# A change to a kernel

A Trainium2 kernel in Tile. Each change is traced through the code before it is run; then its result is given, and at the end why.

## The inputs

From the reference program:

~~~python
kernel_name = 'mk_flamingo_gated_d1_seqx_r8_ee8ec2'
~~~

The reference program's inputs, by name, type and shape:

~~~text
x: float32 [32, 128, 128]
ctx_1024: float32 [32, 128, 128]
g_xattn: float32 [1]
g_ffn: float32 [1]
L0_xattn_Wqkv: float32 [128, 384]
L0_xattn_bqkv: float32 [384]
L0_xattn_Wqkv_aux: float32 [128, 384]
L0_xattn_bqkv_aux: float32 [384]
L0_xattn_Wo: float32 [128, 128]
L0_xattn_bo: float32 [128]
L0_xattn_g: float32 [16]
L0_ffn_gate_w: float32 [64, 128]
L0_ffn_gate_bias: float32 [64]
L0_ffn_We_gate: float32 [64, 128, 64]
L0_ffn_We_up: float32 [64, 128, 64]
L0_ffn_We_down: float32 [64, 64, 128]
L0_ffn_Ws_gate: float32 [128, 64]
L0_ffn_Ws_up: float32 [128, 64]
L0_ffn_Ws_down: float32 [64, 128]
~~~

## The kernel

This version passes the check below.

~~~python
import math
from contextlib import ExitStack
import concourse.bass as bass
import concourse.tile as tile
from concourse import mybir
from concourse.bass import IndirectOffsetOnAxis, ds, ts
from concourse.masks import make_identity
from concourse._compat import with_exitstack
F32 = mybir.dt.float32
I32 = mybir.dt.int32
U32 = mybir.dt.uint32
AF = mybir.ActivationFunctionType
ALU = mybir.AluOpType
AX = mybir.AxisListType
PSUM = bass.MemoryType.PSUM
P = 128
H = 16
DH = 8
SLOT = 32
MX = 2 * DH
BG = 4
E = 64
F = 64
NPAIR = E // 2
PQ = 2
ROUNDS = (3, 3)
QT = 4
NG, TG, TOPK = 8, 4, 8
ROUTE_SCALE = 2.5
BIG = 3.0e38
EPS = 1e-5
ROUND = 12582912.0
AFTER = mybir.DependencyInfo(mybir.DependencyClass.Sync, mybir.DependencyReason.DATA)
@with_exitstack
def gated_block_kernel(
    ctx: ExitStack,
    tc: tile.TileContext,
    x: bass.AP,
    ctx_1024: bass.AP,
    g_xattn: bass.AP,
    g_ffn: bass.AP,
    Wqkv: bass.AP,
    bqkv: bass.AP,
    Wqkv_aux: bass.AP,
    bqkv_aux: bass.AP,
    Wo: bass.AP,
    bo: bass.AP,
    g_head: bass.AP,
    gate_w: bass.AP,
    gate_bias: bass.AP,
    We_gate: bass.AP,
    We_up: bass.AP,
    We_down: bass.AP,
    Ws_gate: bass.AP,
    Ws_up: bass.AP,
    Ws_down: bass.AP,
    out: bass.AP,
):
    nc = tc.nc
    B, S, D = x.shape
    NBLK = B // BG
    TB = BG * S
    const = ctx.enter_context(tc.tile_pool(name="const", bufs=1))
    keep = ctx.enter_context(tc.tile_pool(name="keep", bufs=1))
    dram = ctx.enter_context(tc.tile_pool(name="dram", bufs=1, space=bass.MemoryType.DRAM))
    ictx = ExitStack()
    init = ictx.enter_context(tc.tile_pool(name="init", bufs=1))
    x_sb = []
    for bg in range(NBLK):
        t = keep.tile([P, BG, D], F32, tag=f"x{bg}", name=f"x{bg}")
        x_sb.append(t)
        nc.sync.dma_start(out=t, in_=x[bg * BG : (bg + 1) * BG].rearrange("b t d -> t b d"))
    wqkv_sb = const.tile([P, 3 * D], F32, name="wqkv_sb")
    nc.scalar.dma_start(out=wqkv_sb, in_=Wqkv)
    wqkva_sb = const.tile([P, 3 * D], F32, name="wqkva_sb")
    nc.scalar.dma_start(out=wqkva_sb, in_=Wqkv_aux)
    wo_sb = const.tile([P, D], F32, name="wo_sb")
    for r in range(2):
        for g in range(4):
            p0, h0 = r * 64 + g * MX, g * SLOT + r * MX
            nc.scalar.dma_start(out=wo_sb[p0 : p0 + MX, :], in_=Wo[h0 : h0 + MX, :])
    gw_sb = init.tile([E, D], F32, name="gw_sb")
    nc.scalar.dma_start(out=gw_sb, in_=gate_w)
    brow = init.tile([1, 2, 3 * D], F32, name="brow")
    nc.scalar.dma_start(out=brow[:, 0, :], in_=bqkv.unsqueeze(0))
    nc.scalar.dma_start(out=brow[:, 1, :], in_=bqkv_aux.unsqueeze(0))
    def load_rows(src, n, name, pool=const):
        t = pool.tile([P, n], F32, name=name)
        nc.scalar.dma_start(out=t, in_=src.partition_broadcast(P))
        return t
    gx = load_rows(g_xattn, 1, "gx", init)
    gf = load_rows(g_ffn, 1, "gf", init)
    gh = load_rows(g_head, H, "gh", init)
    bv_bc = load_rows(bqkv[2 * D : 3 * D], D, "bv_bc", init)
    bva_bc = load_rows(bqkv_aux[2 * D : 3 * D], D, "bva_bc", init)
    bo_bc = load_rows(bo, D, "bo_bc", init)
    gb_bc = load_rows(gate_bias, E, "gb_bc")
    wgu_sb = keep.tile([P, 2, E, F], F32, name="wgu_sb")
    wsgu_sb = keep.tile([P, 2, F], F32, name="wsgu_sb")
    wsd_sb = keep.tile([F, D], F32, name="wsd_sb")
    def load_expert_weights(step):
        e0, e1 = step * E // NBLK, (step + 1) * E // NBLK
        for n, w in enumerate((We_gate, We_up)):
            nc.sync.dma_start(
                out=wgu_sb[:, n, e0:e1, :], in_=w[e0:e1].rearrange("e d f -> d e f")
            )
        if step == 0:
            nc.sync.dma_start(out=wsgu_sb[:, 0, :], in_=Ws_gate)
            nc.sync.dma_start(out=wsgu_sb[:, 1, :], in_=Ws_up)
            nc.sync.dma_start(out=wsd_sb, in_=Ws_down)
    NT = [-(-(n * TB * TOPK // P + E - 1) // QT) * QT for n in ROUNDS]
    xslot = [dram.tile([n * P, D], F32, tag=f"xs{c}", name=f"xslot{c}") for c, n in enumerate(NT)]
    yslot = [dram.tile([n * P, D], F32, tag=f"ys{c}", name=f"yslot{c}") for c, n in enumerate(NT)]
    NSP = sum(ROUNDS)
    zero = keep.tile([P, 8 * D], F32, name="zero")
    nc.gpsimd.memset(zero, 0.0)
    def clear_slots():
        for c, n in enumerate(NT):
            rows = xslot[c].rearrange("(a p r) d -> a p (r d)", p=P, r=8)
            for a in range(n // 8):
                nc.sync.dma_start(out=rows[a], in_=zero)
                yield
    ident = const.tile([P, P], F32, name="ident")
    make_identity(nc, ident)
    one = init.tile([1, 1], F32, name="one")
    nc.gpsimd.memset(one, 1.0)
    eps_t = const.tile([P, 1], F32, name="eps_t")
    nc.gpsimd.memset(eps_t, EPS)
    mhalf = const.tile([P, BG], F32, name="mhalf")
    nc.gpsimd.memset(mhalf, -0.5)
    lower = const.tile([P, NG, NG], F32, name="lower")
    nc.gpsimd.memset(lower, 1.0)
    nc.gpsimd.affine_select(
        out=lower,
        in_=lower,
        compare_op=ALU.is_gt,
        fill=0.0,
        base=0,
        pattern=[[1, NG], [-1, NG]],
        channel_multiplier=0,
    )
    ones = const.tile([P, P], F32, name="ones")
    nc.gpsimd.memset(ones, 1.0)
    before = const.tile([P, P], F32, name="before")
    nc.gpsimd.affine_select(
        out=before,
        in_=ones,
        compare_op=ALU.is_gt,
        fill=0.0,
        base=0,
        pattern=[[1, P]],
        channel_multiplier=-1,
    )
    number = const.tile([P, E], F32, name="number")
    nc.gpsimd.iota(
        number, [[1, E]], base=0, channel_multiplier=0, allow_small_or_imprecise_dtypes=True
    )
    tcol = const.tile([P, 2], F32, name="tcol")
    nc.gpsimd.iota(
        tcol, [[P, 2]], base=0, channel_multiplier=1, allow_small_or_imprecise_dtypes=True
    )
    tgx = const.tile([P, 1], F32, name="tgx")
    nc.scalar.activation(tgx, gx, AF.Tanh)
    tgf = const.tile([P, 1], F32, name="tgf")
    nc.scalar.activation(tgf, gf, AF.Tanh)
    gcoef = init.tile([P, 2, H], F32, name="gcoef")
    nc.scalar.activation(gcoef[:, 1, :], gh, AF.Sigmoid)
    nc.vector.tensor_scalar(gcoef[:, 0, :], gcoef[:, 1, :], -1.0, 1.0, ALU.mult, ALU.add)
    wv_sb = const.tile([P, 2, D], F32, name="wv_sb")
    for kind, w in enumerate((wqkv_sb, wqkva_sb)):
        nc.vector.tensor_tensor(
            wv_sb[:, kind].rearrange("p (h e) -> p h e", e=DH),
            w[:, 2 * D : 3 * D].rearrange("p (h e) -> p h e", e=DH),
            gcoef[:, kind, :].unsqueeze(2).to_broadcast([P, H, DH]),
            ALU.mult,
        )
    nc.vector.tensor_scalar(wo_sb, wo_sb, tgx, None, ALU.mult)
    cv = init.tile([P, 2, 2, 4, MX], F32, name="cv")
    for kind, bias in enumerate((bv_bc, bva_bc)):
        for r in range(2):
            nc.vector.tensor_tensor(
                cv[:, kind, r].rearrange("p g (j e) -> p g j e", e=DH),
                bias.rearrange("p (g r j e) -> p r g j e", r=2, j=2, e=DH)[:, r],
                gcoef[:, kind, :]
                .rearrange("p (g r j) -> p r g j", r=2, j=2)[:, r]
                .unsqueeze(3)
                .to_broadcast([P, 4, 2, DH]),
                ALU.mult,
            )
    cvs = init.tile([P, D], F32, name="cvs")
    nc.vector.tensor_tensor(
        cvs,
        cv[:, 0].rearrange("p r g e -> p (r g e)"),
        cv[:, 1].rearrange("p r g e -> p (r g e)"),
        ALU.add,
    )
    wpad = const.tile([P, 3, 2, 4, SLOT], F32, name="wpad")
    nc.gpsimd.memset(wpad, 0.0)
    bpad = init.tile([1, 3, 2, 4, SLOT], F32, name="bpad")
    nc.gpsimd.memset(bpad, 0.0)
    nc.gpsimd.memset(bpad[:, 1:3, :, :, MX : MX + 1], 1.0)
    for n, (w, br, off) in enumerate(((wqkv_sb, 0, 0), (wqkv_sb, 0, D), (wqkva_sb, 1, D))):
        nc.vector.tensor_copy(
            wpad[:, n, :, :, 0:MX],
            w[:, off : off + D].rearrange("p (g r e) -> p r g e", r=2, e=MX),
        )
        nc.vector.tensor_copy(
            bpad[:, n, :, :, 0:MX],
            brow[:, br, off : off + D].rearrange("p (g r e) -> p r g e", r=2, e=MX),
        )
    blk = init.tile([P, H, DH], F32, name="blk")
    nc.gpsimd.memset(blk, 1.0)
    for base, step, mult in ((0, -DH, 1), (DH - 1, DH, -1)):
        nc.gpsimd.affine_select(
            out=blk,
            in_=blk,
            compare_op=ALU.is_ge,
            fill=0.0,
            base=base,
            pattern=[[step, H], [0, DH]],
            channel_multiplier=mult,
        )
    mask = const.tile([P, 4], F32, name="mask")
    nc.vector.tensor_reduce(
        mask, blk[:, :, 0].rearrange("p (g j) -> p j g", j=4), AX.X, ALU.add
    )
    bcol = const.tile([P, 3, 2], F32, name="bcol")
    gwT = const.tile([P, E], F32, name="gwT")
    tgbo = const.tile([P, D], F32, name="tgbo")
    with tc.tile_pool(name="ps_init", bufs=1, space=PSUM) as psi:
        bps = psi.tile([P, 6], F32, name="bps")
        for n in range(3):
            for r in range(2):
                nc.tensor.matmul(
                    bps[:, n * 2 + r : n * 2 + r + 1],
                    bpad[:, n, r].rearrange("p g e -> p (g e)"),
                    one,
                    start=True,
                    stop=True,
                )
        nc.vector.tensor_copy(bcol.rearrange("p n r -> p (n r)"), bps)
        gps = psi.tile([P, E], F32, name="gps")
        nc.tensor.transpose(gps, gw_sb, ident[:E, :E])
        nc.vector.tensor_copy(gwT, gps)
        cps = psi.tile([P, D], F32, name="cps")
        nc.tensor.transpose(cps, cvs, ident)
        cvT = init.tile([P, D], F32, name="cvT")
        nc.vector.tensor_copy(cvT, cps)
        bops = psi.tile([P, D], F32, name="bops")
        nc.tensor.matmul(bops, cvT, wo_sb, start=True, stop=True)
        nc.vector.scalar_tensor_tensor(tgbo, bo_bc, tgx, bops, ALU.mult, ALU.add)
    ictx.close()
    def ln_stats(pool, src, mv):
        st = pool.tile([P, nc.vector.BN_STATS_DIM], F32, tag="bnst", name="bnst", bufs=4)
        nc.vector.bn_stats(st, src)
        nc.vector.bn_aggr(mv, st)
    def norm_scales(mv, rs, pool):
        nc.gpsimd.tensor_scalar(rs, mv[:, :, 1], EPS, None, ALU.add)
        nc.gpsimd.tensor_tensor(rs, rs, mhalf, ALU.pow)
        mr = pool.tile([P, BG], F32, tag="mr", name="mr")
        nc.vector.scalar_tensor_tensor(mr, mv[:, :, 0], -1.0, rs, ALU.mult, ALU.mult)
        return mr
    mv2 = [keep.tile([P, BG, 2], F32, tag=f"mv2_{i}", name=f"mv2_{i}") for i in range(NBLK)]
    xT = {t: keep.tile([P, TB], F32, tag=f"xT{t}", name=f"xT{t}") for t in range(NSP, NBLK)}
    xT_dram = [dram.tile([P, TB], F32, tag=f"xd{t}", name=f"xT_dram{t}") for t in range(NSP)]
    w_dram = {
        t: dram.tile([E, TB], F32, tag=f"wd{t}", name=f"w_dram{t}") for t in range(NSP, NBLK)
    }
    place, table, state = [], [], []
    for c, n in enumerate(ROUNDS):
        place.append(keep.tile([P, n * BG, TOPK], U32, name=f"place{c}"))
        table.append(keep.tile([1, 2, P], I32, name=f"table{c}"))
        state.append(
            {
                k: keep.tile([P, w], F32, tag=f"st_{k}", name=f"{k}{c}")
                for k, w in (("cnt", E), ("tiles", E), ("off", E), ("used", 1), ("owner", 2 * E))
            }
        )
    key_dram = [dram.tile([P, 2, BG, E], F32, tag=f"kd{t}", name=f"key_dram{t}") for t in range(NSP)]
    tops = [keep.tile([P, BG, TOPK], F32, tag=f"tops{t}", name=f"tops{t}") for t in range(NSP)]
    scatters = [[] for _ in ROUNDS]
    V = nc.vector
    def route(t, rt, bank):
        def new(shape, tag):
            return rt.tile([P, *shape], F32, tag=tag, name=f"{tag}_{t}")
        rs = new([BG], "rs2")
        mr = norm_scales(mv2[t], rs, rt)
        xn = rt.tile([P, BG, D], F32, tag="xn2", name=f"xn2_{t}", bufs=2)
        yield
        for i in range(BG):
            nc.scalar.activation(
                xn[:, i, :],
                x_sb[t][:, i, :],
                AF.Identity,
                scale=rs[:, i : i + 1],
                bias=mr[:, i : i + 1],
            )
        yield
        tp = bank(f"xtp{t}")
        for i in range(BG):
            nc.tensor.transpose(tp[:, ts(i, P)], xn[:, i, :], ident)
        xt = xT[t] if t >= NSP else new([TB], "xt")
        nc.scalar.copy(xt, tp)
        if t < NSP:
            nc.sync.dma_start(out=xT_dram[t], in_=xt)
        yield
        lg = bank(f"lg{t}")
        for i in range(BG):
            nc.tensor.matmul(lg[:, ts(i, E)], xt[:, ts(i, P)], gwT, start=True, stop=True)
        s = new([BG, E], "sc")
        sf = s.rearrange("p t e -> p (t e)")
        nc.scalar.activation(sf, lg[:, 0 : BG * E], AF.Exp, scale=-1.0)
        V.tensor_scalar(sf, sf, 1.0, None, ALU.add)
        V.reciprocal(sf, sf)
        yield
        sb = new([BG, E], "sb")
        V.tensor_tensor(sb, s, gb_bc.unsqueeze(1).to_broadcast([P, BG, E]), ALU.add)
        v = sb.rearrange("p t (g m) -> p (t g) m", g=NG)
        G = BG * NG
        hi, lo = new([G, 4], "hi4"), new([G, 4], "lo4")
        V.tensor_tensor(hi, v[:, :, 0:4], v[:, :, 4:8], ALU.max)
        V.tensor_tensor(lo, v[:, :, 0:4], v[:, :, 4:8], ALU.min)
        for m in (2, 1):
            h2, l2, mn = new([G, m], f"hi{m}"), new([G, m], f"lo{m}"), new([G, m], f"mn{m}")
            V.tensor_tensor(mn, hi[:, :, 0:m], hi[:, :, m : 2 * m], ALU.min)
            V.tensor_tensor(l2, lo[:, :, 0:m], lo[:, :, m : 2 * m], ALU.max)
            V.tensor_tensor(h2, hi[:, :, 0:m], hi[:, :, m : 2 * m], ALU.max)
            V.tensor_tensor(l2, l2, mn, ALU.max)
            hi, lo = h2, l2
        gs = new([BG, NG], "gs")
        V.tensor_tensor(gs.rearrange("p t g -> p (t g)"), hi[:, :, 0], lo[:, :, 0], ALU.add)
        yield
        other = gs.unsqueeze(2).to_broadcast([P, BG, NG, NG])
        own = gs.unsqueeze(3).to_broadcast([P, BG, NG, NG])
        gt, eq = new([BG, NG, NG], "gt"), new([BG, NG, NG], "eq")
        V.tensor_tensor(gt, other, own, ALU.is_gt)
        V.tensor_tensor(eq, other, own, ALU.is_equal)
        V.tensor_tensor(eq, eq, lower.unsqueeze(1).to_broadcast([P, BG, NG, NG]), ALU.mult)
        V.tensor_tensor(gt, gt, eq, ALU.add)
        gm = new([G], "gm")
        V.tensor_reduce(gm, gt.rearrange("p t i j -> p (t i) j"), AX.X, ALU.add)
        V.tensor_scalar(gm, gm, float(TG), None, ALU.is_lt)
        pen = new([G], "pen")
        V.tensor_scalar(pen, gm, BIG, -BIG, ALU.mult, ALU.add)
        yield
        mkg = sb.rearrange("p t (g m) -> p (t g) m", g=NG)
        V.tensor_tensor(mkg, v, gm.unsqueeze(2).to_broadcast([P, G, E // NG]), ALU.mult)
        V.tensor_tensor(mkg, mkg, pen.unsqueeze(2).to_broadcast([P, G, E // NG]), ALU.add)
        rp = new([BG, E], "rp")
        for i in range(BG):
            top = rt.tile([P, TOPK], F32, tag="top", name=f"top{t}_{i}", bufs=4)
            V.max(top, sb[:, i, :])
            V.match_replace(rp[:, i, :], top, sb[:, i, :], -3.3e38)
        sel = rp
        V.tensor_tensor(sel, rp, sb, ALU.not_equal)
        yield
        both = new([2, BG, E], "both")
        tw = both[:, 1]
        V.tensor_tensor(tw, sel, s, ALU.mult)
        den = new([BG], "den")
        V.tensor_reduce(den, tw, AX.X, ALU.add)
        V.tensor_scalar(den, den, 1e-20, None, ALU.add)
        V.reciprocal(den, den)
        V.tensor_tensor(tw, tw, den.unsqueeze(2).to_broadcast([P, BG, E]), ALU.mult)
        if t >= NSP:
            V.tensor_scalar(tw, tw, ROUTE_SCALE, None, ALU.mult)
            yield
            wp = bank(f"wp{t}")
            for i in range(BG):
                nc.tensor.transpose(wp[0:E, ts(i, P)], tw[:, i, :], ident)
            wT = rt.tile([E, TB], F32, tag="wT", name=f"wT{t}")
            nc.scalar.copy(wT, wp[0:E, :])
            nc.sync.dma_start(out=w_dram[t], in_=wT)
            return
        c = 0
        while t >= sum(ROUNDS[: c + 1]):
            c += 1
        t0 = sum(ROUNDS[:c])
        st = state[c]
        if t == t0:
            for k in st:
                nc.gpsimd.memset(st[k], 0.0)
        pf = new([BG, E], "pf")
        nc.gpsimd.tensor_copy(pf[:, 0], sel[:, 0])
        for i in range(1, BG):
            nc.gpsimd.tensor_tensor(pf[:, i], pf[:, i - 1], sel[:, i], ALU.add)
        yield
        pp = bank(f"pos{t}")[:, 0 : (BG + 1) * E].rearrange("p (t e) -> p t e", e=E)
        nc.tensor.matmul(pp[:, 0:BG], before, sel, start=True, stop=False)
        nc.tensor.matmul(pp[:, 1:BG], ones, pf[:, 0 : BG - 1], start=False, stop=True)
        nc.tensor.matmul(pp[:, BG], ones, pf[:, BG - 1], start=True, stop=True)
        nxt, up, more = new([E], "nxt"), new([E], "up"), new([E], "more")
        V.tensor_tensor(nxt, pp[:, BG], st["cnt"], ALU.add)
        V.tensor_scalar(up, nxt, 1.0 / P, 0.5 - 0.5 / P, ALU.mult, ALU.add)
        V.tensor_scalar(up, up, ROUND, None, ALU.add)
        V.tensor_scalar(up, up, ROUND, None, ALU.subtract)
        V.tensor_tensor(more, up, st["tiles"], ALU.subtract)
        end, base = new([E], "end"), new([E], "base")
        V.tensor_tensor_scan(end, ones[:, 0:E], more, st["used"], ALU.mult, ALU.add)
        V.tensor_tensor(base, end, more, ALU.subtract)
        offn, thr, shift, diff = (new([E], k) for k in ("offn", "thr", "shift", "diff"))
        V.tensor_tensor(offn, base, st["tiles"], ALU.subtract)
        V.tensor_scalar(offn, offn, float(P), None, ALU.mult)
        V.scalar_tensor_tensor(thr, st["tiles"], float(P), st["cnt"], ALU.mult, ALU.subtract)
        V.tensor_tensor(shift, st["cnt"], offn, ALU.add)
        V.tensor_tensor(diff, st["off"], offn, ALU.subtract)
        def every(a):
            return a.unsqueeze(1).to_broadcast([P, BG, E])
        key, low = both[:, 0], new([BG, E], "low")
        V.tensor_tensor(low, pp[:, 0:BG], every(thr), ALU.is_lt)
        V.tensor_tensor(key, pp[:, 0:BG], every(shift), ALU.add)
        yield
        V.tensor_tensor(low, low, every(diff), ALU.mult)
        V.tensor_tensor(key, key, low, ALU.add)
        V.scalar_tensor_tensor(key, key, 1.0, sel, ALU.add, ALU.mult)
        for i in range(BG):
            V.max(tops[t][:, i, :], key[:, i, :])
        nc.sync.dma_start(out=key_dram[t], in_=both)
        i0 = (t - t0) * BG
        V.tensor_scalar(place[c][:, i0 : i0 + BG, :], tops[t], -1.0, None, ALU.add)
        yield
        V.scalar_tensor_tensor(diff, more, 0.0, diff, ALU.is_gt, ALU.mult)
        V.tensor_tensor(st["off"], st["off"], diff, ALU.subtract)
        V.tensor_copy(st["cnt"], nxt)
        V.tensor_copy(st["tiles"], up)
        V.tensor_copy(st["used"], end[:, E - 1 : E])
        own = st["owner"]
        for n in range(2):
            o = own[:, ts(n, E)]
            V.scalar_tensor_tensor(o, base, tcol[:, n : n + 1], o, ALU.is_le, ALU.add)
            V.scalar_tensor_tensor(o, end, tcol[:, n : n + 1], o, ALU.is_gt, ALU.add)
        for i in range(BG):
            for r in range(TOPK):
                k = nc.gpsimd.indirect_dma_start(
                    out=xslot[c],
                    out_offset=IndirectOffsetOnAxis(ap=place[c][:, i0 + i, r : r + 1], axis=0),
                    in_=xn[:, i, :],
                    in_offset=None,
                ).ins
                tc.declare_no_dep(k, group=f"scatter{c}", reason="a slot holds one token")
                tc.add_to_no_dep_group(f"scatter{c}", k)
                scatters[c].append(k.name)
            yield
        if t + 1 == t0 + ROUNDS[c]:
            owner = new([2, E], "ownr")
            V.scalar_tensor_tensor(
                owner,
                own.rearrange("p (n e) -> p n e", e=E),
                float(ROUNDS[c]),
                number.unsqueeze(1).to_broadcast([P, 2, E]),
                ALU.subtract,
                ALU.mult,
            )
            oc = new([2], "oc")
            V.tensor_reduce(oc, owner, AX.X, ALU.add)
            orow = bank(f"orow{c}")
            for n in range(2):
                nc.tensor.matmul(
                    orow[0:1, ts(n, P)], oc[:, n : n + 1], ident, start=True, stop=True
                )
            V.tensor_copy(table[c].rearrange("p n e -> p (n e)"), orow[0:1, 0 : 2 * P])
    with ExitStack() as actx:
        fix = actx.enter_context(tc.tile_pool(name="fix", bufs=1))
        lp = actx.enter_context(tc.tile_pool(name="lp", bufs=2))
        work = actx.enter_context(tc.tile_pool(name="work", bufs=2))
        ps_s = actx.enter_context(tc.tile_pool(name="ps_s", bufs=3, space=PSUM))
        ps_m = actx.enter_context(tc.tile_pool(name="ps_m", bufs=2, space=PSUM))
        vpads = [
            [fix.tile([P, BG, 4, 4, SLOT], F32, tag=f"v{n}_{kind}", name=f"v{n}_{kind}") for kind in range(2)]
            for n in range(2)
        ]
        for pair in vpads:
            for t in pair:
                nc.gpsimd.memset(t, 0.0)
                tv = t.rearrange("p i g (r j) e -> p (i g r) j e", j=2)
                for j in range(2):
                    nc.gpsimd.memset(tv[:, :, j, MX + j : MX + j + 1], 1.0)
        nmpads = [fix.tile([P, 4, 4, SLOT], F32, tag=f"nm{n}", name=f"nm{n}") for n in range(3)]
        for t in nmpads:
            nc.gpsimd.memset(t, 0.0)
        def bank(name):
            return ps_m.tile([P, 512], F32, tag="m", name=name)
        def banks(name):
            return ps_s.tile([P, 2, 512], F32, tag="s", name=name)
        groups = {}
        bd_of = {}
        def prepare(bg):
            ctx_sb = lp.tile([P, BG, D], F32, tag="ctx", name=f"ctx{bg}")
            nc.sync.dma_start(
                out=ctx_sb, in_=ctx_1024[bg * BG : (bg + 1) * BG].rearrange("b t d -> t b d")
            )
            load_expert_weights(bg)
            mv = lp.tile([P, BG, 2], F32, tag="mv", name=f"mv{bg}")
            rs = lp.tile([P, BG], F32, tag="rs", name=f"rs{bg}")
            for i in range(BG):
                ln_stats(work, x_sb[bg][:, i, :], mv[:, i, :])
                if i == 1:
                    yield
            mr = norm_scales(mv, rs, lp)
            xn = lp.tile([P, BG, D], F32, tag="xn", name=f"xn{bg}", bufs=1)
            for i in range(BG):
                nc.scalar.activation(
                    xn[:, i, :],
                    x_sb[bg][:, i, :],
                    AF.Identity,
                    scale=rs[:, i : i + 1],
                    bias=mr[:, i : i + 1],
                )
            yield
            srcT = lp.tile([P, 2, TB], F32, tag="srcT", name=f"srcT{bg}", bufs=1)
            for n, src in enumerate((xn, ctx_sb)):
                tp = bank(f"tp{bg}_{n}")
                for i in range(BG):
                    nc.tensor.transpose(tp[:, ts(i, P)], src[:, i, :], ident)
                nc.scalar.copy(srcT[:, n], tp)
                if n == 0:
                    nc.gpsimd.tensor_tensor(
                        x_sb[bg], x_sb[bg], tgbo.unsqueeze(1).to_broadcast([P, BG, D]), ALU.add
                    )
                yield
            qkk = [
                lp.tile([P, 2, TB], F32, tag=f"qk{n}", name=f"qk{bg}_{n}") for n in range(3)
            ]
            for n, kind in enumerate((0, 0, 1)):
                for r in range(2):
                    pp = bank(f"pp{bg}_{n}_{r}")
                    nc.tensor.matmul(
                        pp,
                        wpad[:, n, r].rearrange("p g e -> p (g e)"),
                        srcT[:, kind],
                        start=True,
                        stop=True,
                    )
                    nc.scalar.activation(
                        qkk[n][:, r], pp, AF.Identity, bias=bcol[:, n, r : r + 1]
                    )
                    yield
            vs = vpads[bg % 2]
            for kind in range(2):
                vp = bank(f"vp{bg}_{kind}")
                for i in range(BG):
                    nc.tensor.matmul(
                        vp[:, ts(i, D)],
                        srcT[:, kind, ts(i, P)],
                        wv_sb[:, kind],
                        start=True,
                        stop=True,
                    )
                v4 = vp.rearrange("p (ig r j e) -> p ig r j e", r=2, j=2, e=DH)
                o4 = vs[kind].rearrange("p i g (r j) e -> p (i g) r j e", j=2)
                for j in range(2):
                    nc.scalar.copy(
                        o4[:, :, :, j, j * DH : (j + 1) * DH], v4[:, :, :, j, :]
                    )
                yield
            groups[bg] = (qkk[0], (qkk[1], qkk[2]), vs)
        def block_diagonal(b, n):
            bg, i = divmod(b, BG)
            t = lp.tile([P, 2, 2, S], F32, tag=f"bd{n}", name=f"bd{b}_{n}")
            src = groups[bg][0] if n == 0 else groups[bg][1][n - 1]
            for j in range(2):
                nc.scalar.activation(
                    t[:, :, j, :], src[:, :, ts(i, S)], AF.Copy, scale=mask[:, j : j + 1]
                )
            bd_of[b, n] = t
        def unit_parts(u):
            b, kind = divmod(u, 2)
            bg, i = divmod(b, BG)
            q, ks, vs = groups[bg]
            return b, kind, i, q, ks[kind], vs[kind], bd_of[b, 0], bd_of[b, 1 + kind]
        nm_of = {}
        def scores_max(u):
            b, kind = divmod(u, 2)
            if kind == 0:
                block_diagonal(b, 0)
            block_diagonal(b, 1 + kind)
            b, kind, i, q, k, v, qbd, kbd = unit_parts(u)
            nm = nmpads[u % 3]
            sp = [banks(f"sp{u}_{gp}").rearrange("p g (n s) -> p g n s", s=S) for gp in range(2)]
            for r in range(2):
                for g in range(4):
                    p0 = g * SLOT
                    nc.tensor.matmul(
                        sp[g // 2][:, g % 2, 2 * r : 2 * r + 2, :],
                        q[p0 : p0 + MX, r, ts(i, S)],
                        kbd[p0 : p0 + MX, r],
                        start=True,
                        stop=True,
                    )
            for gp in range(2):
                nc.vector.tensor_reduce(
                    nm[:, :, 2 * gp : 2 * gp + 2, MX].rearrange("p b g -> p g b"),
                    sp[gp],
                    AX.X,
                    ALU.max,
                    negate=True,
                )
            nm_of[u] = nm
        qa_of = {}
        def queries(u):
            b, kind, i, q, k, v, qbd, kbd = unit_parts(u)
            nm = nm_of.pop(u)
            nt = bank(f"nt{u}")
            for n in range(4):
                nc.tensor.transpose(
                    nt[:, ts(n, S)], nm[:, n].rearrange("p g e -> p (g e)"), ident
                )
            qa = work.tile([P, 2, 2, S], F32, tag="qa", name=f"qa{u}")
            nc.vector.tensor_tensor(
                qa,
                nt.rearrange("p (r j s) -> p r j s", r=2, j=2),
                qbd,
                ALU.add,
            )
            qa_of[u] = qa
        p_of = {}
        def softmax(u):
            b, kind, i, q, k, v, qbd, kbd = unit_parts(u)
            qa = qa_of.pop(u)
            pt = [
                work.tile([P, 2, 4, S], F32, tag="pt", name=f"pt{u}_{gp}", bufs=3)
                for gp in range(2)
            ]
            st = [banks(f"st{u}_{gp}").rearrange("p g (n s) -> p g n s", s=S) for gp in range(2)]
            for r in range(2):
                for g in range(4):
                    p0 = g * SLOT
                    nc.tensor.matmul(
                        st[g // 2][:, g % 2, 2 * r : 2 * r + 2, :],
                        k[p0 : p0 + MX + 1, r, ts(i, S)],
                        qa[p0 : p0 + MX + 1, r],
                        start=True,
                        stop=True,
                    )
            for gp in range(2):
                nc.scalar.activation(
                    pt[gp], st[gp], AF.Exp, scale=1.0 / math.sqrt(DH)
                )
            p_of[u] = pt
        osb_of = {}
        def values(u):
            b, kind, i, q, k, v, qbd, kbd = unit_parts(u)
            pt = p_of.pop(u)
            op = bank(f"op{u}").rearrange("p (n s) -> p n s", s=S)
            for r in range(2):
                for j in range(2):
                    for g in range(4):
                        nc.tensor.matmul(
                            op[g * SLOT : (g + 1) * SLOT, r],
                            v[:, i, g, 2 * r + j, :],
                            pt[g // 2][:, g % 2, 2 * r + j, :],
                            start=j == 0,
                            stop=j == 1,
                        )
            if kind == 0:
                osb_of[b] = work.tile([P, 4, S], F32, tag="osb", name=f"osb{b}")
            nc.scalar.copy(osb_of[b][:, 2 * kind : 2 * kind + 2, :], op[:, 0:2])
            return osb_of.pop(b) if kind else None
        def divide(b, osb):
            ot = bank(f"ot{b}")
            for n in range(4):
                nc.tensor.transpose(ot[:, ts(n, S)], osb[:, n, :], ident)
            oh = ot.rearrange("p (n e) -> p n e", e=SLOT)
            rd = work.tile([P, H, 2], F32, tag="rd", name=f"rd{b}")
            nc.vector.reciprocal(rd, oh[:, :, MX : MX + 2])
            at = work.tile([P, H, 2, DH], F32, tag="at", name=f"at{b}")
            nc.vector.tensor_tensor(
                at,
                oh[:, :, 0:MX].rearrange("p n (j e) -> p n j e", e=DH),
                rd.unsqueeze(3).to_broadcast([P, H, 2, DH]),
                ALU.mult,
            )
            mix = work.tile([P, D], F32, tag="mix", name=f"mix{b}")
            af = at.rearrange("p n j e -> p (n j e)")
            nc.gpsimd.tensor_tensor(mix, af[:, 0:D], af[:, D : 2 * D], ALU.add)
            return mix
        def project(b, mix):
            bg, i = divmod(b, BG)
            mt = bank(f"mt{b}")
            nc.tensor.transpose(mt[:, 0:S], mix, ident)
            msb = work.tile([P, S], F32, tag="msb", name=f"msb{b}")
            nc.scalar.copy(msb, mt[:, 0:S])
            yp = bank(f"yp{b}")
            nc.tensor.matmul(yp[:, 0:D], msb, wo_sb, start=True, stop=True)
            nc.vector.tensor_tensor(
                x_sb[bg][:, i, :], yp[:, 0:D], x_sb[bg][:, i, :], ALU.add
            )
            ln_stats(work, x_sb[bg][:, i, :], mv2[bg][:, i, :])
        for _ in prepare(0):
            pass
        NU = 2 * B
        steps = iter(())
        got, mixed = None, None
        rt = actx.enter_context(tc.tile_pool(name="rt", bufs=1))
        clear = clear_slots()
        for _ in range(4):
            next(clear)
        routing = iter(())
        routed = 0
        for u in range(NU + 4):
            if u % (2 * BG) == 0 and u // (2 * BG) + 1 < NBLK:
                steps = prepare(u // (2 * BG) + 1)
            if 0 <= u - 1 < NU:
                queries(u - 1)
            if u < NU:
                scores_max(u)
            if mixed is not None:
                project(*mixed)
                mixed = None
            if got is not None:
                mixed = (got[0], divide(*got))
                got = None
            next(steps, None)
            if 0 <= u - 1 < NU:
                softmax(u - 1)
            next(steps, None)
            if 0 <= u - 2 < NU:
                osb = values(u - 2)
                if osb is not None:
                    got = ((u - 2) // 2, osb)
            if u % (2 * BG) == 2 * BG - 1:
                for _ in steps:
                    pass
            next(clear, None)
            for _ in range(2):
                if next(routing, routing) is routing and routed + 1 < NBLK:
                    if u >= 2 * BG * (routed + 1) + 3:
                        routing = route(routed, rt, bank)
                        routed += 1
        for _ in clear:
            pass
        for _ in routing:
            pass
        assert got is None
        if mixed is not None:
            project(*mixed)
    with ExitStack() as mctx:
        fix = mctx.enter_context(tc.tile_pool(name="mfix", bufs=1))
        rt = mctx.enter_context(tc.tile_pool(name="rt2", bufs=1))
        hp = mctx.enter_context(tc.tile_pool(name="hp", bufs=2))
        ps_x = mctx.enter_context(tc.tile_pool(name="ps_x", bufs=1, space=PSUM))
        ps_g = mctx.enter_context(tc.tile_pool(name="ps_g", bufs=2, space=PSUM))
        ps_h = mctx.enter_context(tc.tile_pool(name="ps_h", bufs=1, space=PSUM))
        ps_y = mctx.enter_context(tc.tile_pool(name="ps_y", bufs=1, space=PSUM))
        ps_d = mctx.enter_context(tc.tile_pool(name="ps_d", bufs=1, space=PSUM))
        def bank(name):
            return ps_x.tile([P, 512], F32, tag="x", name=name)
        wd_sb = fix.tile([F, E, D], F32, name="wd_sb")
        wp_sb = fix.tile([P, NPAIR, D], F32, name="wp_sb")
        for e0 in range(0, E, 16):
            nc.scalar.dma_start(
                out=wd_sb[:, e0 : e0 + 16, :],
                in_=We_down[e0 : e0 + 16].rearrange("e f d -> f e d"),
            )
        for e0 in range(0, E, 16):
            nc.scalar.dma_start(
                out=wp_sb[:, e0 // 2 : e0 // 2 + 8, :],
                in_=We_down[e0 : e0 + 16].rearrange("(p e) f d -> (e f) p d", e=2),
            )
        rscale = fix.tile([P, 1], F32, name="rscale")
        V.tensor_scalar(rscale, tgf, ROUTE_SCALE, None, ALU.mult)
        def experts(name, xt, wgu, wd):
            gu = ps_g.tile([P, QT, 2, F], F32, tag="g", name=f"gu{name}")
            for n in range(QT):
                nc.tensor.matmul(
                    gu[:, n],
                    xt[:, n, :],
                    wgu[n],
                    start=True,
                    stop=True,
                )
            h = hp.tile([P, QT, F], F32, tag="h", name=f"h{name}")
            nc.scalar.activation(h, gu[:, :, 0, :], AF.Silu)
            V.tensor_tensor(h, h, gu[:, :, 1, :], ALU.mult)
            yield
            ht = ps_h.tile([P, 512], F32, tag="h", name=f"ht{name}")
            for n in range(QT):
                nc.tensor.transpose(ht[0:F, ts(n, P)], h[:, n, :], ident)
            hts = hp.tile([F, 512], F32, tag="hts", name=f"hts{name}")
            V.tensor_copy(hts, ht[0:F, :])
            yield
            y = ps_y.tile([P, QT * D], F32, tag="y", name=f"y{name}")
            for n in range(QT):
                nc.tensor.matmul(
                    y[:, ts(n, D)], hts[:, ts(n, P)], wd[n], start=True, stop=True
                )
            return y
        def shared(t):
            xt = hp.tile([P, TB], F32, tag="xst", name=f"xst{t}", bufs=1)
            nc.sync.dma_start(out=xt, in_=xT_dram[t])
            yield
            yield
            yield
            y = yield from experts(
                f"s{t}",
                xt.rearrange("p (t s) -> p t s", s=P),
                [wsgu_sb] * BG,
                [wsd_sb] * BG,
            )
            xs = x_sb[t].rearrange("p t d -> p (t d)")
            V.scalar_tensor_tensor(xs, y, tgf, xs, ALU.mult, ALU.add)
        def quad(c, q):
            xq = hp.tile([P, QT, D], F32, tag="xq", name=f"xq{c}_{q}", bufs=3)
            k = nc.sync.dma_start(
                out=xq,
                in_=xslot[c][q * QT * P : (q + 1) * QT * P].rearrange("(t p) d -> p t d", p=P),
            ).ins
            for name in scatters[c]:
                tc.add_manual_dep(k, name, AFTER)
            yield
            yield
            yield
            tp = ps_x.tile([P, 512], F32, tag="x", name=f"xq{c}_{q}t")
            for n in range(QT):
                nc.tensor.transpose(tp[:, ts(n, P)], xq[:, n, :], ident)
            xt = hp.tile([P, QT, P], F32, tag="xqt", name=f"xqt{c}_{q}")
            nc.scalar.copy(xt.rearrange("p n s -> p (n s)"), tp)
            e = []
            for n in range(QT):
                a, b = divmod(q * QT + n, P)
                e.append(
                    nc.tensor.value_load(table[c][0:1, a, b : b + 1], min_val=0, max_val=E - 1)
                )
            yield
            y = yield from experts(
                f"{c}_{q}",
                xt,
                [wgu_sb[:, :, ds(v, 1), :].rearrange("p a o f -> p a (o f)") for v in e],
                [wd_sb[:, ds(v, 1)].rearrange("p o d -> p (o d)") for v in e],
            )
            ysb = hp.tile([P, QT, D], F32, tag="ysb", name=f"ysb{c}_{q}", bufs=2)
            nc.scalar.copy(ysb.rearrange("p t d -> p (t d)"), y)
            nc.scalar.dma_start(
                out=yslot[c][q * QT * P : (q + 1) * QT * P].rearrange("(t p) d -> p t d", p=P),
                in_=ysb,
            )
        keys = {}
        def combine(c, i):
            t, n = divmod(sum(ROUNDS[:c]) * BG + i, BG)
            if n == 0:
                keys[t] = hp.tile([P, 2, BG, E], F32, tag="key", name=f"key{t}")
                nc.sync.dma_start(out=keys[t], in_=key_dram[t])
            yg = hp.tile([P, TOPK, D], F32, tag="yg", name=f"yg{c}_{i}", bufs=4)
            for r in range(TOPK):
                nc.gpsimd.indirect_dma_start(
                    out=yg[:, r, :],
                    out_offset=None,
                    in_=yslot[c],
                    in_offset=IndirectOffsetOnAxis(ap=place[c][:, i, r : r + 1], axis=0),
                )
            m = hp.tile([P, TOPK, E], F32, tag="m", name=f"m{c}_{i}", bufs=1)
            sh = hp.tile([P, TOPK], F32, tag="sh", name=f"sh{c}_{i}", bufs=5)
            V.tensor_tensor(
                m,
                keys[t][:, 0, n].unsqueeze(1).to_broadcast([P, TOPK, E]),
                tops[t][:, n, :].unsqueeze(2).to_broadcast([P, TOPK, E]),
                ALU.is_equal,
            )
            V.tensor_tensor(
                m, m, keys[t][:, 1, n].unsqueeze(1).to_broadcast([P, TOPK, E]), ALU.mult
            )
            V.tensor_reduce(sh, m, AX.X, ALU.add)
            V.tensor_scalar(sh, sh, rscale, None, ALU.mult)
            yield
            V.tensor_tensor(yg, yg, sh.unsqueeze(2).to_broadcast([P, TOPK, D]), ALU.mult)
            w = TOPK // 2
            while w:
                V.tensor_tensor(yg[:, 0:w], yg[:, 0:w], yg[:, w : 2 * w], ALU.add)
                w //= 2
            ob = hp.tile([P, D], F32, tag="ob", name=f"ob{c}_{i}", bufs=3)
            V.tensor_tensor(ob, yg[:, 0, :], x_sb[t][:, n, :], ALU.add)
            nc.sync.dma_start(out=out[t * BG + n], in_=ob)
        def every_combine(c):
            live = []
            for i in range(ROUNDS[c] * BG):
                k = combine(c, i)
                next(k)
                live.append(k)
                if len(live) > 3:
                    for _ in live.pop(0):
                        pass
                yield
            for k in live:
                for _ in k:
                    pass
                yield
        def every_quad(c):
            live = []
            todo = [quad(c, q) for q in range(NT[c] // QT)]
            t0 = sum(ROUNDS[:c])
            todo += [shared(t) for t in range(t0, t0 + ROUNDS[c])]
            while live or todo:
                if todo:
                    live.append(todo.pop(0))
                for k in list(live):
                    try:
                        next(k)
                    except StopIteration:
                        live.remove(k)
                yield
        def dense():
            cws = {}
            def load_weights(t, n):
                cw = hp.tile([P, PQ, TB], F32, tag="cw", name=f"cw{t}_{n}", bufs=3)
                rows = w_dram[t].rearrange("(n p e) t -> n e p t", p=PQ, e=2)
                for e in range(2):
                    nc.sync.dma_start(
                        out=cw[e * F : (e + 1) * F], in_=rows[n, e].partition_broadcast(F)
                    )
                cws[t, n] = cw
            def down(t, yp, n, h):
                nc.tensor.matmul(
                    yp,
                    wp_sb[:, n, :] if n < NPAIR else wsd_sb,
                    h if n < NPAIR else h[0:F],
                    start=n == 0,
                    stop=n == NPAIR,
                )
            def finish(t, yp):
                ysb = hp.tile([P, TB], F32, tag="dysb", name=f"dysb{t}", bufs=1)
                nc.scalar.activation(ysb, yp, AF.Identity, scale=tgf)
                yt = bank(f"yt{t}")
                for i in range(BG):
                    nc.tensor.transpose(yt[:, ts(i, P)], ysb[:, ts(i, P)], ident)
                osb = hp.tile([P, BG, D], F32, tag="dosb", name=f"dosb{t}", bufs=1)
                V.tensor_tensor(
                    osb.rearrange("p t d -> p (t d)"),
                    yt,
                    x_sb[t].rearrange("p t d -> p (t d)"),
                    ALU.add,
                )
                nc.sync.dma_start(
                    out=out[t * BG : (t + 1) * BG].rearrange("b t d -> t b d"), in_=osb
                )
            waiting = []
            for t in range(NSP, NBLK):
                yp = ps_d.tile([P, TB], F32, tag="dy", name=f"dy{t}")
                load_weights(t, 0)
                for n in range(NPAIR + 1):
                    m = P if n < NPAIR else F
                    if n % PQ == 0 and n + PQ < NPAIR:
                        load_weights(t, n // PQ + 1)
                    gu = [
                        ps_d.tile([P, TB], F32, tag=f"d{k}", name=f"d{k}{t}_{n}") for k in range(2)
                    ]
                    for k in range(2):
                        lhsT = (
                            wgu_sb[:, k, 2 * n : 2 * n + 2, :].rearrange("p e f -> p (e f)")
                            if n < NPAIR
                            else wsgu_sb[:, k, :]
                        )
                        nc.tensor.matmul(gu[k][0:m], lhsT, xT[t], start=True, stop=True)
                    sg = hp.tile([P, TB], F32, tag="sg", name=f"sg{t}_{n}")
                    nc.scalar.activation(sg[0:m], gu[0][0:m], AF.Silu)
                    if n < NPAIR:
                        V.tensor_tensor(sg, sg, cws[t, n // PQ][:, n % PQ, :], ALU.mult)
                    h = hp.tile([P, TB], F32, tag="dh", name=f"dh{t}_{n}", bufs=2)
                    V.tensor_tensor(h[0:m], gu[1][0:m], sg[0:m], ALU.mult)
                    waiting.append((t, yp, n, h))
                    if len(waiting) > 1:
                        done = waiting.pop(0)
                        down(*done)
                        if done[2] == NPAIR:
                            finish(done[0], done[1])
                    yield
                if t + 1 < NBLK:
                    for done in waiting:
                        down(*done)
                    finish(t, yp)
                    waiting = []
            for done in waiting:
                down(*done)
            finish(done[0], done[1])
        def advance(steps, n=1):
            there = False
            for _ in range(n):
                there = next(steps, steps) is not steps
            return there
        last = route(NBLK - 1, rt, bank)
        pairs = dense()
        for c in range(len(ROUNDS)):
            back = every_combine(c - 1) if c > 0 else iter(())
            for n, _ in enumerate(every_quad(c)):
                advance(last)
                if n % 4 == 0:
                    advance(pairs)
                if n % 3 == 2:
                    advance(back)
            for _ in back:
                pass
        back = every_combine(len(ROUNDS) - 1)
        while advance(pairs, 3) | advance(back):
            pass
_INS = [
    "x",
    "ctx_1024",
    "g_xattn",
    "g_ffn",
    "L0_xattn_Wqkv",
    "L0_xattn_bqkv",
    "L0_xattn_Wqkv_aux",
    "L0_xattn_bqkv_aux",
    "L0_xattn_Wo",
    "L0_xattn_bo",
    "L0_xattn_g",
    "L0_ffn_gate_w",
    "L0_ffn_gate_bias",
    "L0_ffn_We_gate",
    "L0_ffn_We_up",
    "L0_ffn_We_down",
    "L0_ffn_Ws_gate",
    "L0_ffn_Ws_up",
    "L0_ffn_Ws_down",
]
_OUTS = [((32, 128, 128), "float32")]
def kernel(**inputs):
    import numpy as _np
    import concourse.bacc as _bacc
    import concourse.tile as _tile
    from concourse import mybir as _mybir
    from concourse.bass_utils import run_bass_kernel_spmd as _run
    nc = _bacc.Bacc("TRN2", target_bir_lowering=False, num_devices=1)
    arrays, args = {}, []
    for name in _INS:
        a = _np.ascontiguousarray(inputs[name])
        arrays[f"in_{name}_dram"] = a
        args.append(
            nc.dram_tensor(
                f"in_{name}_dram", a.shape, _mybir.dt.from_np(a.dtype), kind="ExternalInput"
            ).ap()
        )
    for i, (shape, dtype) in enumerate(_OUTS):
        dt = _mybir.dt.from_np(_np.dtype(dtype))
        args.append(nc.dram_tensor(f"out_{i}_dram", shape, dt, kind="ExternalOutput").ap())
    with _tile.TileContext(nc) as tc:
        gated_block_kernel(tc, *args)
    r = _run(nc, [arrays], core_ids=[0])
    got = tuple(r.results[0][f"out_{i}_dram"] for i in range(len(_OUTS)))
    return got[0]
~~~

## The check

Each version is built for the chip and then run in the instruction-level simulator with its race detector on. The run must end, and the outputs must be finite and agree with the reference within bounds. A version can fail by a data race, a semaphore race, a deadlock, NaN or inf, wrong values, a read of memory that it has not written, or a refusal by the build. The simulator fills memory that was never written with NaN and refuses most reads of bytes that still belong to an earlier tile. Tile gives a tile its slot at its first write; tiles of one tag take their slots in the order in which the code first writes them, while other ready work may be reordered; a deadlock over slots is found when the kernel is built.

## Change 1, to the kernel above

~~~diff
--- before.py
+++ after.py
@@ -23,13 +23,19 @@
 F = 64
 NPAIR = E // 2
 PQ = 2
-ROUNDS = (3, 3)
+ROUNDS = (4, 3)
 QT = 4
 NG, TG, TOPK = 8, 4, 8
 ROUTE_SCALE = 2.5
 BIG = 3.0e38
 EPS = 1e-5
 ROUND = 12582912.0
+ORDERED = {
+    mybir.EngineType.PE,
+    mybir.EngineType.Activation,
+    mybir.EngineType.DVE,
+    mybir.EngineType.SP,
+}
 AFTER = mybir.DependencyInfo(mybir.DependencyClass.Sync, mybir.DependencyReason.DATA)
 @with_exitstack
 def gated_block_kernel(
@@ -279,6 +285,11 @@
     key_dram = [dram.tile([P, 2, BG, E], F32, tag=f"kd{t}", name=f"key_dram{t}") for t in range(NSP)]
     tops = [keep.tile([P, BG, TOPK], F32, tag=f"tops{t}", name=f"tops{t}") for t in range(NSP)]
     scatters = [[] for _ in ROUNDS]
+    to_scatter = []
+    def scatter_some(n):
+        for _ in range(min(n, len(to_scatter))):
+            f, *a = to_scatter.pop(0)
+            f(*a)
     V = nc.vector
     def route(t, rt, bank):
         def new(shape, tag):
@@ -381,9 +392,9 @@
             for k in st:
                 nc.gpsimd.memset(st[k], 0.0)
         pf = new([BG, E], "pf")
-        nc.gpsimd.tensor_copy(pf[:, 0], sel[:, 0])
+        V.tensor_copy(pf[:, 0], sel[:, 0])
         for i in range(1, BG):
-            nc.gpsimd.tensor_tensor(pf[:, i], pf[:, i - 1], sel[:, i], ALU.add)
+            V.tensor_tensor(pf[:, i], pf[:, i - 1], sel[:, i], ALU.add)
         yield
         pp = bank(f"pos{t}")[:, 0 : (BG + 1) * E].rearrange("p (t e) -> p t e", e=E)
         nc.tensor.matmul(pp[:, 0:BG], before, sel, start=True, stop=False)
@@ -429,18 +440,18 @@
             o = own[:, ts(n, E)]
             V.scalar_tensor_tensor(o, base, tcol[:, n : n + 1], o, ALU.is_le, ALU.add)
             V.scalar_tensor_tensor(o, end, tcol[:, n : n + 1], o, ALU.is_gt, ALU.add)
-        for i in range(BG):
-            for r in range(TOPK):
-                k = nc.gpsimd.indirect_dma_start(
-                    out=xslot[c],
-                    out_offset=IndirectOffsetOnAxis(ap=place[c][:, i0 + i, r : r + 1], axis=0),
-                    in_=xn[:, i, :],
-                    in_offset=None,
-                ).ins
-                tc.declare_no_dep(k, group=f"scatter{c}", reason="a slot holds one token")
-                tc.add_to_no_dep_group(f"scatter{c}", k)
-                scatters[c].append(k.name)
-            yield
+        def scatter(i, r):
+            k = nc.gpsimd.indirect_dma_start(
+                out=xslot[c],
+                out_offset=IndirectOffsetOnAxis(ap=place[c][:, i0 + i, r : r + 1], axis=0),
+                in_=xn[:, i, :],
+                in_offset=None,
+            ).ins
+            tc.declare_no_dep(k, group=f"scatter{c}", reason="a slot holds one token")
+            tc.add_to_no_dep_group(f"scatter{c}", k)
+            scatters[c].append(k.name)
+        to_scatter.extend((scatter, i, r) for i in range(BG) for r in range(TOPK))
+        yield
         if t + 1 == t0 + ROUNDS[c]:
             owner = new([2, E], "ownr")
             V.scalar_tensor_tensor(
@@ -514,7 +525,7 @@
                     nc.tensor.transpose(tp[:, ts(i, P)], src[:, i, :], ident)
                 nc.scalar.copy(srcT[:, n], tp)
                 if n == 0:
-                    nc.gpsimd.tensor_tensor(
+                    nc.vector.tensor_tensor(
                         x_sb[bg], x_sb[bg], tgbo.unsqueeze(1).to_broadcast([P, BG, D]), ALU.add
                     )
                 yield
@@ -670,34 +681,37 @@
                 rd.unsqueeze(3).to_broadcast([P, H, 2, DH]),
                 ALU.mult,
             )
-            mix = work.tile([P, D], F32, tag="mix", name=f"mix{b}")
-            af = at.rearrange("p n j e -> p (n j e)")
-            nc.gpsimd.tensor_tensor(mix, af[:, 0:D], af[:, D : 2 * D], ALU.add)
-            return mix
-        def project(b, mix):
-            bg, i = divmod(b, BG)
+            return at.rearrange("p n j e -> p (n j e)")
+        def mix(b, af):
             mt = bank(f"mt{b}")
-            nc.tensor.transpose(mt[:, 0:S], mix, ident)
+            for kind in range(2):
+                nc.tensor.matmul(
+                    mt[:, 0:S], af[:, ts(kind, D)], ident, start=kind == 0, stop=kind == 1
+                )
             msb = work.tile([P, S], F32, tag="msb", name=f"msb{b}")
             nc.scalar.copy(msb, mt[:, 0:S])
+            return msb
+        def project(b, msb):
+            bg, i = divmod(b, BG)
             yp = bank(f"yp{b}")
             nc.tensor.matmul(yp[:, 0:D], msb, wo_sb, start=True, stop=True)
             nc.vector.tensor_tensor(
                 x_sb[bg][:, i, :], yp[:, 0:D], x_sb[bg][:, i, :], ALU.add
             )
             ln_stats(work, x_sb[bg][:, i, :], mv2[bg][:, i, :])
+        actx.enter_context(tc.manual_schedule(engines=ORDERED))
         for _ in prepare(0):
             pass
         NU = 2 * B
         steps = iter(())
-        got, mixed = None, None
+        got, divided, mixed = None, None, None
         rt = actx.enter_context(tc.tile_pool(name="rt", bufs=1))
         clear = clear_slots()
         for _ in range(4):
             next(clear)
         routing = iter(())
         routed = 0
-        for u in range(NU + 4):
+        for u in range(NU + 5):
             if u % (2 * BG) == 0 and u // (2 * BG) + 1 < NBLK:
                 steps = prepare(u // (2 * BG) + 1)
             if 0 <= u - 1 < NU:
@@ -707,8 +721,11 @@
             if mixed is not None:
                 project(*mixed)
                 mixed = None
+            if divided is not None:
+                mixed = (divided[0], mix(*divided))
+                divided = None
             if got is not None:
-                mixed = (got[0], divide(*got))
+                divided = (got[0], divide(*got))
                 got = None
             next(steps, None)
             if 0 <= u - 1 < NU:
@@ -722,18 +739,18 @@
                 for _ in steps:
                     pass
             next(clear, None)
+            scatter_some(4)
             for _ in range(2):
                 if next(routing, routing) is routing and routed + 1 < NBLK:
-                    if u >= 2 * BG * (routed + 1) + 3:
+                    if u >= 2 * BG * (routed + 1) + 4:
                         routing = route(routed, rt, bank)
                         routed += 1
         for _ in clear:
             pass
         for _ in routing:
             pass
-        assert got is None
-        if mixed is not None:
-            project(*mixed)
+        scatter_some(len(to_scatter))
+        assert got is None and divided is None and mixed is None
     with ExitStack() as mctx:
         fix = mctx.enter_context(tc.tile_pool(name="mfix", bufs=1))
         rt = mctx.enter_context(tc.tile_pool(name="rt2", bufs=1))
@@ -976,13 +993,13 @@
             for _ in range(n):
                 there = next(steps, steps) is not steps
             return there
+        mctx.enter_context(tc.manual_schedule(engines=ORDERED))
         last = route(NBLK - 1, rt, bank)
         pairs = dense()
         for c in range(len(ROUNDS)):
             back = every_combine(c - 1) if c > 0 else iter(())
             for n, _ in enumerate(every_quad(c)):
-                advance(last)
-                if n % 4 == 0:
+                if not advance(last) and n % 4 == 0:
                     advance(pairs)
                 if n % 3 == 2:
                     advance(back)
~~~

### Trace

1. Hunks in order.
 - `ROUNDS = (4, 3)`: alters `NSP`, `NT`, `xslot`, `yslot`, `place`, `tops`, `key_dram`, `xT`, `w_dram`.
 - `ORDERED`: names PE, Activation, DVE, SP.
 - `to_scatter`, `scatter_some`: a host-side queue of deferred scatters.
 - `pf`: moved from Pool to DVE.
 - `scatter(i, r)`: closure over `xn`, `place[c]`, `i0`; one yield replaces four.
 - `x_sb += tgbo`: moved to DVE.
 - `mix`: the Pool add and transpose become two accumulating matmuls into `mt`; the pipeline gains the `divided` stage.
 - `manual_schedule` in both phases; loop to `NU + 5`; route threshold `+ 4`; `scatter_some(4)` per trip.
 - Last phase: dense pairs advance only once `last` is exhausted.

2. Sizes. B=32, NBLK=8, TB=512. Round 0: 4*512*8/128 = 128, +63 = 191, rounded up to 192 tiles. Round 1: 96+63 = 159, giving 160. `tcol` and `table` hold 256 tiles; the highest index is 191, so a=1, b=63. `clear_slots` has 192/8 = 24 and 20 trips, both whole. At most 128+63 = 191 tiles are used, which fits. Keys stay below 24576+1, exact in fp32. SBUF: one `xT` (2048 bytes) goes away, `tops` gains 128 bytes and `place0` 128, so `keep` shrinks.

3. Does the owner arithmetic hold with four blocks in a round? Each block of a round adds 1 outside an expert's range and 2 inside; subtracting `float(ROUNDS[c])` leaves 0 or 1. `nxt` reaches 2048, and k+0.496 and k+0.504 round correctly. State tags `st_*` have one slot. Round 1's memset comes at t=4, after route(3) traced its last read of `own`, because routes are sequential.

4. Attention pipeline tail. NU=64. `values(63)` runs at u=65, divide at 66, mix at 67, project at 68, and `range(NU + 5)` ends at 68. The assert holds. For block t the last unit 8t+7 has values at 8t+9, divide 8t+10, mix 8t+11, project 8t+12 = 8(t+1)+4. Route(t) may start at that u, and `project` stands earlier in the body, so `mv2[t]` and `x_sb[t]` are complete.

5. `mix`: `mt = af0.T @ ident + af1.T @ ident`, start on the first and stop on the second, 128 columns in one bank. That is the transposed sum. `at` has 256 columns, and n = (2*kind+r)*4+g puts each kind in its own half. `at` and `msb` (bufs=2) are each read one trip later and written every second trip. SBUF operands and a PSUM output are legal for PE. The two matmuls are adjacent, so no other `start` falls between them in that bank.

6. Deferred scatters and `xn2` (bufs=2). Route(0) is created at u=12 and takes its first step there. Two steps per trip follow: 2,3 at 13, 4,5 at 14, 6,7 at 15, 8,9 at 16, 10,11 at 17. The queue fills at u=17, and 32 scatters go out over u=18..25. Route(1) starts at 20 and fills at 25, after that trip's `scatter_some`. Route(2) rewrites route(0)'s slot at u=29, later than 25. Route(6) fills at 65; 12 go by 68, and `scatter_some(len(to_scatter))` issues the remaining 20 before the pool closes. Every name reaches `scatters[c]` before `quad` reads it.

7. Are the slots cleared before they are scattered into? Clears: a=0..3 first, then a=4+u. At u=18 clear a=22 is traced, then four scatters; a=23 comes at u=19, after them. It zeroes tiles 184..191. Block 0 uses at most 32+63 = 95 tiles, so no row of those scatters lies there, and later blocks follow the clear. The clear touches `xslot[0]`, not a group member, so Tile orders it after an overlapping scatter. Whether all four are kept in its history is not printed; the actual rows are disjoint. Round 1's clears finish at u=39, and its scatters start near u=50. Values survive, with a small doubt over a conservative detector.

8. Ordered engines and `pt` (bufs=3). At trip u, softmax(u-1) writes a second `pt` that needs the first `pt` of u-2, whose reader `values(u-2)` is traced later. Is there a cycle? ACT stops at that exp. PE has the `st` matmuls, then the second `next(steps)`, then values. That step uses at most one `m` bank; its PE inputs (`srcT`, `xn`, `ctx`) were written in earlier steps, before this exp on ACT. Its ACT reader is blocked, so its bank stays held. `op` takes the other bank, whose reader is traced before the exp. PE therefore reaches values and ACT resumes. No cycle.

9. Other attention slots: `s` has 3 buffers, and both `sp` readers are traced before `st`. `bd`, `qa`, `osb`, `qk` are each read before their second successor is written; `qk` of bg+1 is first written at 8bg+2, after the last softmax of bg-1 at 8bg. `pos` is read only in its own step.

10. Last phase: dense now covers only t=7, whose `xT[7]` and `w_dram[7]` come from `last`. Route(7) yields eight times, n=0..7. At n=8 it performs the `wT` copy and store and returns, `advance(last)` is False, and 8%4==0 starts dense after the write. A read-before-write does not occur.

11. `xst` has bufs=1 and SP is ordered, so DMA xst(t+1) waits for gu(t), traced two iterations later. Round 0: shared(0..3) start at 48..51, gu at 51..54. PE work before those is quads whose `xq` loads are at or before 47. Dense at n=52 is step 11 and uses weights loaded at step 8. Free.

12. Round 1 adds combines. xst(5) is issued at 41 and waits for gu(4) at 43. If a key load fell between them, DVE would wait behind SP, PE behind DVE: a cycle. `back` at n=3k+2 starts i=k; n=41 is i=13, n=44 is i=14. Key loads need i%4==0; i=12 was at n=38, ahead on SP. The `ob` slot at n=41 needs the store of i=7, issued at n=32. Dense at n=44 is step 24; it loads chunk 13 but consumes chunk 12, loaded at step 22, n=36. gu(5) at 44 clears xst(6).

13. Remaining quad slots: xq(k+3) is loaded after quad k's transposes in the same iteration; `xqt`, `h`, `hts` are read one step later with two buffers. `yg` holds four live combines with bufs=4. Dense's `h` and `cw` rotate likewise. PSUM: 1+2+1+1+3 = 8 banks, unchanged.

14. Weighing. No value fault and no cycle was found. The riskiest new access is the clear of a=23 traced after four scatters, closed by the 95-tile bound on block 0; the tightest order is `xst` against the key loads, closed by i=12 falling at n=38. Forecast: the version should pass, with residual risk of a race report or a slot deadlock.

Verdict before the run: it passes the check (chance of passing: 77 in 100).

### Result

The version passed the check.

## Why change 1 passed

A near version read memory that it had not written, or went out of bounds:

~~~text
RuntimeError: Attempt to read data for sbuf tensor xT7_214 (id: 61) accessed memory that's uninitialized
~~~

From that version to this one:

~~~diff
--- before.py
+++ after.py
@@ -1000,6 +1000,5 @@
             back = every_combine(c - 1) if c > 0 else iter(())
             for n, _ in enumerate(every_quad(c)):
-                advance(last)
-                if n % 4 == 0:
+                if not advance(last) and n % 4 == 0:
                     advance(pairs)
                 if n % 3 == 2:
~~~

The easiest place to break is the start of `dense`. With `ROUNDS = (4, 3)`, `NSP` is 7, so `dense` covers only block 7. That block's `xT[7]` and `w_dram[7]` are written by `last = route(NBLK - 1, rt, bank)` in the same phase. The first step of `dense` loads `w_dram[7]` and uses `xT[7]` in its `gu` matmuls.

`route(7)` writes `xT[7]` in its third step (n=2) and stores `w_dram[7]` in its ninth (n=8). The near version called `advance(last)` and then, at n=0, `advance(pairs)`. The matmuls therefore stood in the code before `nc.scalar.copy(xt, tp)`, and Tile had no earlier write to order them after. Its message names `xT7_214` as uninitialized. `w_dram[7]` would be read too early as well, though no message names it.

`if not advance(last) and n % 4 == 0` keeps `dense` back until `route(7)` has returned. That happens at n=8, which is also a multiple of four, so `dense` starts right after the store.

The starting kernel had the unconditional form too. With `ROUNDS = (3, 3)` its `dense` began at block 6, which the attention phase had already routed; block 7 came 33 `dense` steps later. The deciding rule, that never-written memory may as a rule not be read, comes from the check's text and the message.

The trace in hindsight. Step 10 decided it: eight yields, return at n=8, then the first `dense` step, which is exactly the read that the near version got wrong. Step 14 ranked the clear of a=23 as riskiest instead, though its row arithmetic holds. The pass settles the doubt left in step 7 about a detector report on clears against scatters, and the slot-deadlock doubts of steps 8, 11 and 12, for the build and the simulator. How many scatters Tile keeps in its history stays unprinted, and a chip run is not run.

To carry over. When a round size or split constant changes which block a consumer generator starts with, count the producer generator's yields and check that the write stands in the code before the consumer's first read.
